# A change to a kernel

A Trainium2 kernel in Tile for eight cores. Each change is traced through the code before it is run; then its result is given, and at the end why.

## The inputs

From the reference program:

~~~python
kernel_name = 'mk_xattn_seq_d1_seqx_r2_7e8176'
_drawn_inputs = setup_float32
def setup_float32(seed: int=0):
    np.random.seed(seed)
    _w = jnp.asarray
    def _rec_inputs():
        import jax
        import jax.numpy as jnp
        _rk = jax.random.key(0)
        x = -0.000125 + 0.9999 * jax.random.normal(jax.random.fold_in(_rk, 1), (16, 100, 512), jnp.float32)
        _lenS = 100 - jax.random.randint(jax.random.fold_in(_rk, 7), (16,), 0, max(1, 100 // 4) + 1, jnp.int32)
        _lenS2 = 722 - jax.random.randint(jax.random.fold_in(_rk, 8), (16,), 0, max(1, 722 // 4) + 1, jnp.int32)
        _ctx_512P = jax.random.normal(jax.random.fold_in(_rk, 11), (16, 16, 256), jnp.float32)
        _ctx_512c = jax.random.dirichlet(jax.random.fold_in(_rk, 511), 0.3 * jnp.ones((16,), jnp.float32), (16, 722))
        _ctx_512t = jnp.einsum('bsk,bkd->bsd', _ctx_512c, _ctx_512P)
        _ctx_512t = _ctx_512t * jax.lax.rsqrt(jnp.mean(jnp.square(_ctx_512t)) + 1e-12) * 0.953939
        ctx_512 = 0.000227908 + 0.99994 * (_ctx_512t + 0.3 * jax.random.normal(jax.random.fold_in(_rk, 611), (16, 722, 256), jnp.float32))
        return (x, ctx_512)
    x, ctx_512 = _rec_inputs()
    def _L0_xattn_setup():
        import jax, jax.numpy as jnp
        import numpy as np
        B, T, E = (8, 2048, 512)
        M, L = (128, 256)
        EPS = 1e-06
        key = jax.random.key(0)
        ks = jax.random.split(key, 5)
        return {'emb': jax.random.normal(ks[0], (B, T, E), dtype=jnp.float32), 'latent': jax.random.normal(ks[1], (B, M, L), dtype=jnp.float32), 'Wq': jax.random.normal(ks[2], (E, E), dtype=jnp.float32) * (1.0 / np.sqrt(E)), 'bq': jnp.zeros((E,), dtype=jnp.float32), 'Wk': jax.random.normal(ks[3], (L, E), dtype=jnp.float32) * (1.0 / np.sqrt(L)), 'bk': jnp.zeros((E,), dtype=jnp.float32), 'Wv': jax.random.normal(ks[4], (L, E), dtype=jnp.float32) * (1.0 / np.sqrt(L)), 'bv': jnp.zeros((E,), dtype=jnp.float32), 'gamma': jnp.ones((E,), dtype=jnp.float32), 'beta': jnp.zeros((E,), dtype=jnp.float32)}
    _L0_xattn_all = _L0_xattn_setup()
    _L0_xattn_in = {k: v for k, v in _L0_xattn_all.items() if k in ('Wq', 'bq', 'Wk', 'bk', 'Wv', 'bv', 'gamma', 'beta')}
    del _L0_xattn_all
    return {'x': x, 'ctx_512': ctx_512, 'L0_xattn_Wq': _L0_xattn_in['Wq'], 'L0_xattn_bq': _L0_xattn_in['bq'], 'L0_xattn_Wk': _L0_xattn_in['Wk'], 'L0_xattn_bk': _L0_xattn_in['bk'], 'L0_xattn_Wv': _L0_xattn_in['Wv'], 'L0_xattn_bv': _L0_xattn_in['bv'], 'L0_xattn_gamma': _L0_xattn_in['gamma'], 'L0_xattn_beta': _L0_xattn_in['beta']}
def setup_float32(seed=0):
    import zlib
    import numpy as np
    out = dict(_drawn_inputs(seed))
    spreads = {'L0_xattn_bq': (0.0, 0.1),
     'L0_xattn_bk': (0.0, 0.1),
     'L0_xattn_bv': (0.0, 0.1),
     'L0_xattn_gamma': (1.0, 0.2),
     'L0_xattn_beta': (0.0, 0.1)}
    factors = {}
    for name, (base, spread) in spreads.items():
        noise = np.random.default_rng([zlib.crc32(name.encode()), seed]).standard_normal(out[name].shape)
        drawn = base * np.exp(spread * noise) if base else spread * noise
        out[name] = jnp.asarray(drawn.astype(out[name].dtype))
    for name, factor in factors.items():
        out[name] = (out[name] * factor).astype(out[name].dtype)
    return out
def setup_inputs():
    return {k: jnp.asarray(v).astype(jnp.bfloat16) for k, v in setup_float32(0).items()}
~~~

## The kernel

This version passes the check below.

~~~python
import math
from contextlib import ExitStack
import concourse.tile as tile
from concourse import bass, mybir
from concourse.libnrt import PhysicalAddress, logical_to_physical_core_id
from concourse.replica_groups import get_dma_mask_from_physical
FP32 = mybir.dt.float32
BF16 = mybir.dt.bfloat16
AF = mybir.ActivationFunctionType
ALU = mybir.AluOpType
AX = mybir.AxisListType
ET = mybir.EngineType
T, E, L, M, NB = 100, 512, 256, 722, 2
NJ = 6
P = 121
FULL = 120
SCALE = 1.0 / math.sqrt(E)
EPS = 1e-6
def input_shard_spec():
    return {
        "x": (("core_a", "core_b", "hbm"), None, None),
        "ctx_512": (("core_a", "core_b", "hbm"), None, None),
    }
def _phys_of(logical):
    return PhysicalAddress.from_phys(logical_to_physical_core_id(logical))
def kernel(tc: tile.TileContext, ins: dict, outs: list) -> None:
    nc = tc.nc
    with ExitStack() as st:
        _body(nc, tc, ins, outs, st)
def _body(nc, tc, ins, outs, st):
    x, ctx = ins["x"], ins["ctx_512"]
    wq, wk, wv = ins["L0_xattn_Wq"], ins["L0_xattn_Wk"], ins["L0_xattn_Wv"]
    bq, bk, bv = ins["L0_xattn_bq"], ins["L0_xattn_bk"], ins["L0_xattn_bv"]
    gamma, beta = ins["L0_xattn_gamma"], ins["L0_xattn_beta"]
    out = outs[0]
    PS = bass.MemoryType.PSUM
    H = E // 2
    sb = st.enter_context(tc.tile_pool(name="sb", bufs=1))
    ps_t = st.enter_context(tc.tile_pool(name="ps_t", bufs=2, space=PS))
    ps_a = st.enter_context(tc.tile_pool(name="ps_a", bufs=2, space=PS))
    ps_b = st.enter_context(tc.tile_pool(name="ps_b", bufs=2, space=PS))
    ps_y = st.enter_context(tc.tile_pool(name="ps_y", bufs=2, space=PS))
    x_n = sb.tile([T, NB, E], BF16, name="x_n")
    wq_n = [sb.tile([128, 4, 256], BF16, name=f"wq_n{h}") for h in range(2)]
    wk_n = sb.tile([128, 2, E], BF16, name="wk_n")
    wv_n = sb.tile([128, 3, E], BF16, name="wv_n")
    ctx_n = [sb.tile([128, NJ, L], BF16, name=f"ctx_n{b}") for b in range(NB)]
    bq_c = sb.tile([128, 2, 2], BF16, name="bq_c")
    bk_c = sb.tile([128, 2, 2], BF16, name="bk_c")
    gam = sb.tile([T, E], BF16, name="gam")
    bet = sb.tile([T, E], BF16, name="bet")
    ident = sb.tile([128, 128], BF16, name="ident")
    ones = sb.tile([128, 128], BF16, name="ones")
    inv128 = sb.tile([128, 128], BF16, name="inv128")
    junk = sb.tile([128, E], BF16, name="junk")
    gath = [sb.tile([T, 8, E], BF16, name=f"gath{b}") for b in range(NB)]
    coll = st.enter_context(tc.collective(replica_groups=[list(range(8))], shared_outs=[g[:, 1:8, :] for g in gath], sems=8))
    with tc.manual_schedule():
        nc.scalar.preload_act_table_set("natural_log_exp_and_others")
        nc.scalar.dma_start(out=bq_c[:], in_=bq[:].rearrange("(h p i) -> p h i", h=2, i=2))
        nc.scalar.dma_start(out=bk_c[:], in_=bk[:].rearrange("(h p i) -> p h i", h=2, i=2))
        nc.sync.dma_start(out=x_n[:], in_=x.rearrange("b t e -> t b e"))
        nc.vector.memset(ones[:], 1.0)
        nc.vector.memset(wv_n[:, 2, :], 0.0)
        nc.gpsimd.dma_start(out=wv_n[0:1, 2, :], in_=bv[:].rearrange("(o f) -> o f", o=1))
        nc.gpsimd.memset(ident[:], 0.0)
        nc.gpsimd.affine_select(out=ident[:], in_=ident[:], compare_op=ALU.not_equal, fill=1.0,
                                base=0, pattern=[[-1, 128]], channel_multiplier=1)
        nc.vector.memset(inv128[:], 1.0 / 128)
        for b in range(NB):
            nc.vector.memset(ctx_n[b][96:128, 2:NJ, :], 0.0)
        def load_wq(h):
            nc.sync.dma_start(out=wq_n[h][:], in_=wq[:, 256 * h:256 * (h + 1)].rearrange("(k p) f -> p k f", p=128))
        load_wq(0)
        nc.sync.dma_start(out=wk_n[:], in_=wk.rearrange("(c p) f -> p c f", p=128))
        load_wq(1)
        def load_ctx(b, lo, hi):
            nc.sync.dma_start(out=ctx_n[b][0:FULL, lo:hi, :],
                              in_=ctx[b, 0:FULL * NJ, :].rearrange("(p j) l -> p j l", j=NJ)[:, lo:hi, :])
        def load_ctx_rest(b, eng):
            eng.dma_start(out=ctx_n[b][FULL:P, 0:2, :],
                          in_=ctx[b, FULL * NJ:M, :].rearrange("(p j) l -> p j l", p=1))
        load_ctx(0, 0, 3)
        nc.sync.dma_start(out=wv_n[:, 0:2, :], in_=wv.rearrange("(c p) f -> p c f", p=128))
        load_ctx(0, 3, NJ)
        load_ctx_rest(0, nc.gpsimd)
        load_ctx_rest(1, nc.gpsimd)
        load_ctx(1, 0, NJ)
        nc.sync.dma_start(out=gam[:], in_=gamma[:].partition_broadcast(T))
        nc.sync.dma_start(out=bet[:], in_=beta[:].partition_broadcast(T))
        wu = ps_y.tile([128, 512], FP32, name="y")
        def warm(n, dst):
            for i in range(n):
                nc.tensor.matmul(dst[:].rearrange("p (a b) -> p a b", b=128), ones[:],
                                 ones[:].unsqueeze(1).to_broadcast([128, 4, 128]), start=True, stop=True)
        warm(5, wu)
        xT = sb.tile([128, 4, NB, T], BF16, name="xT")
        nms = sb.tile([T, NB], FP32, name="nms")
        x_c = sb.tile([T, NB, E], BF16, name="x_c")
        for b in range(NB):
            pt = ps_t.tile([128, 4, T], BF16, name="pt")
            for k in range(4):
                nc.tensor.transpose(pt[:, k, :], x_n[:, b, k * 128:(k + 1) * 128], ident[:T, :T])
            nc.vector.tensor_copy(xT[:, :, b, :], pt[:])
            nc.scalar.activation(junk[:T], x_n[:, b, :], AF.Copy, scale=-1.0 / E, accum_out=nms[:, b:b + 1])
        for b in range(NB):
            nc.vector.tensor_scalar(x_c[:, b, :], x_n[:, b, :], nms[:, b:b + 1], None, ALU.add)
        qT = sb.tile([128, 4, NB * T], BF16, name="qT")
        pms = {}
        def q_mm(c):
            h, i = divmod(c, 2)
            pool = ps_a if h == 0 else ps_b
            pms[c] = pool.tile([128, NB * T], FP32, name="pa" if h == 0 else "pb")
            for bs in ([slice(0, 1), slice(1, 2)] if h == 0 else [slice(0, 2)]):
                for k in range(4):
                    nc.tensor.matmul(pms[c][:, bs.start * T:bs.stop * T], wq_n[h][:, k, i::2], xT[:, k, bs, :],
                                     start=(k == 0), stop=(k == 3))
            if i == 0:
                nc.vector.tensor_scalar(qT[:, c, :], pms[c][:], bq_c[:, h, i:i + 1], None, ALU.add)
            else:
                nc.scalar.activation(qT[:, c, :], pms[c][:], AF.Identity, bias=bq_c[:, h, i:i + 1])
        cT = [sb.tile([128, 2, NJ, P], BF16, name=f"cT{b}") for b in range(NB)]
        w = [sb.tile([P, NJ, T], BF16, name=f"w{b}") for b in range(NB)]
        wn = [sb.tile([P, NJ, T], BF16, name=f"wn{b}") for b in range(NB)]
        nmx = [sb.tile([P, NJ], FP32, name=f"nmx{b}") for b in range(NB)]
        sm = [sb.tile([P, NJ], FP32, name=f"sm{b}") for b in range(NB)]
        rs = [sb.tile([P, NJ], FP32, name=f"rs{b}") for b in range(NB)]
        wcT = [sb.tile([128, 3, T], BF16, name=f"wcT{b}") for b in range(NB)]
        ss = [sb.tile([T, 2], FP32, name=f"ss{b}") for b in range(NB)]
        sse = [sb.tile([T, 1], FP32, name=f"sse{b}") for b in range(NB)]
        lnv = [sb.tile([T, 1], FP32, name=f"lnv{b}") for b in range(NB)]
        rstd = [sb.tile([T, 1], FP32, name=f"rstd{b}") for b in range(NB)]
        yg = [sb.tile([T, E], BF16, name=f"yg{b}") for b in range(NB)]
        ys, pws, scs = {}, {}, {}
        def ctx_T(b, h, eng):
            pt = ps_t.tile([128, 2, 3, 122], BF16, name="pt")
            hs = slice(3 * h, 3 * h + 3)
            for l in range(2):
                for i in range(3):
                    nc.tensor.transpose(pt[:, l, i, :P], ctx_n[b][:P, 3 * h + i, l * 128:(l + 1) * 128], ident[:P, :P])
            if eng is nc.scalar:
                nc.scalar.copy(cT[b][:, :, hs, :], pt[:, :, :, :P])
            else:
                eng.tensor_copy(cT[b][:, :, hs, :], pt[:, :, :, :P])
        def scores(b, h):
            alt = (b, h) == (1, 0)
            sc = (ps_y if alt else ps_b).tile([P, 3, T], FP32, name="y" if alt else "pb")
            scs[b, h] = sc
            tsl = slice(b * T, (b + 1) * T)
            for l in range(2):
                for i in range(3):
                    nc.tensor.matmul(sc[:, i, :], cT[b][:, l, 3 * h + i, :], qpT[:, l, tsl],
                                     start=(i == 0 and l == 0), stop=False)
            nc.tensor.matmul(sc[:], inv128[:, :P], cb[:, tsl].unsqueeze(1).to_broadcast([128, 3, T]),
                             start=False, stop=True)
        def smax(b, h):
            nc.vector.tensor_reduce(nmx[b][:, 3 * h:3 * h + 3], scs[b, h][:], AX.X, ALU.max, negate=True)
        def sexp(b, h):
            for i in range(3):
                j = 3 * h + i
                nc.scalar.activation(w[b][:, j, :], scs[b, h][:, i, :], AF.Exp, bias=nmx[b][:, j:j + 1],
                                     accum_out=sm[b][:, j:j + 1])
        def recip(b, h):
            hs = slice(3 * h, 3 * h + 3)
            nc.vector.reciprocal(rs[b][:, hs], sm[b][:, hs])
        def snorm(b, h, eng):
            hs = slice(3 * h, 3 * h + 3)
            eng.tensor_tensor(wn[b][:, hs, :], w[b][:, hs, :], rs[b][:, hs].unsqueeze(2).to_broadcast([P, 3, T]),
                              ALU.mult)
        def wctx(b, h):
            if h == 0:
                pws[b, 0] = ps_a.tile([128, T], FP32, name="pa")
                pws[b, 1] = ps_a.tile([128, 2, T], FP32, name="pa")
            for i in range(3):
                j = 3 * h + i
                k = P if j < 2 else FULL
                for l in (1, 2, 0):
                    lhs = ctx_n[b][:k, j, l * 128:(l + 1) * 128] if l < 2 else ones[:k, :128]
                    dst = pws[b, 0][:] if l == 0 else pws[b, 1][:, l - 1, :]
                    nc.tensor.matmul(dst, lhs, wn[b][:k, j, :], start=(j == 0 and l < 2), stop=(j == NJ - 1 and l != 1))
        def y_alloc(b):
            for e in range(2):
                ys[b, e] = (ps_y if b == 0 else ps_t).tile([128, E], FP32, name="y" if b == 0 else "pt")
        def y_res(b):
            if b == 0:
                y_alloc(b)
            for e in range(2):
                nc.tensor.matmul(ys[b, e][:T, :H], ident[:T, :T], x_c[:, b, e * H:(e + 1) * H], start=True, stop=False)
        def evict_w(b):
            if b == 0:
                nc.vector.tensor_copy(wcT[b][:, 1:3, :], pws[b, 1][:])
                nc.vector.tensor_copy(wcT[b][:, 0, :], pws[b, 0][:])
            else:
                nc.scalar.copy(wcT[b][:, 1:3, :], pws[b, 1][:])
                nc.scalar.copy(wcT[b][:, 0, :], pws[b, 0][:])
        def y_val(b):
            for e in range(2):
                es = slice(e * H, (e + 1) * H)
                for l in (1, 2, 0):
                    nc.tensor.matmul(ys[b, e][:T, :H], wcT[b][:, l, :], wv_c[:, l, es], start=False, stop=(l == 0))
        def sq(b, e):
            nc.scalar.activation(junk[:T, :H], ys[b, e][:T, :H], AF.Square, scale=1.0 / math.sqrt(E),
                                 accum_out=ss[b][:, e:e + 1])
        def ygm(b, e):
            nc.vector.tensor_tensor(yg[b][:, e * H:(e + 1) * H], ys[b, e][:T, :H], gam[:, e * H:(e + 1) * H], ALU.mult)
        def sse_(b):
            nc.vector.tensor_scalar(sse[b][:], ss[b][:, 0:1], EPS, None, ALU.add)
        def rstd_(b):
            nc.scalar.activation(lnv[b][:], ss[b][:, 1:2], AF.Ln, bias=sse[b][:])
            nc.scalar.activation(rstd[b][:], lnv[b][:], AF.Exp, scale=-0.5)
        def ln_out(b):
            for e in range(2):
                es = slice(e * H, (e + 1) * H)
                nc.vector.scalar_tensor_tensor(gath[b][:, 0, es], yg[b][:, es], rstd[b][:], bet[:, es], ALU.mult, ALU.add)
        qpT = sb.tile([128, 2, NB * T], BF16, name="qpT")
        cb = sb.tile([128, NB * T], BF16, name="cb")
        wvs = sb.tile([128, 3], FP32, name="wvs")
        wv_c = sb.tile([128, 3, E], BF16, name="wv_c")
        def rowsum_v(c):
            nc.vector.tensor_scalar(wv_c[:, c, :], wv_n[:, c, :], -1.0 / E, None, ALU.mult, ALU.add,
                                    accum_out=wvs[:, c:c + 1])
        q_mm(0)
        q_mm(1)
        rowsum_v(2)
        wkT = sb.tile([128, 4, 2, 128], BF16, name="wkT")
        for h in range(2):
            pt = ps_t.tile([128, 2, 2, 128], BF16, name="pt")
            for i in range(2):
                for l in range(2):
                    nc.tensor.transpose(pt[:, i, l, :], wk_n[:, l, 256 * h + i:256 * (h + 1):2], ident[:])
            if h == 0:
                nc.vector.tensor_copy(wkT[:, 0:2, :, :], pt[:])
            else:
                nc.scalar.copy(wkT[:, 2:4, :, :], pt[:])
        q_mm(2)
        q_mm(3)
        pq = [ps_a.tile([128, NB * T], FP32, name="pa") for l in range(2)]
        def qp_mm(c):
            for l in range(2):
                nc.tensor.matmul(pq[l][:], wkT[:, c, l, :], qT[:, c, :], start=(c == 0), stop=(c == 3))
        pc = ps_y.tile([128, NB * T], FP32, name="y")
        def pc_mm(c):
            h, i = divmod(c, 2)
            nc.tensor.matmul(pc[:], bk_c[:, h, i:i + 1].to_broadcast([128, 128]), qT[:, c, :],
                             start=(c == 0), stop=(c == 3))
        rowsum_v(1)
        ctx_T(0, 0, nc.vector)
        qp_mm(0)
        qp_mm(1)
        qp_mm(2)
        qp_mm(3)
        for c in range(4):
            pc_mm(c)
        nc.scalar.mul(qpT[:, 0, :], pq[0][:], SCALE)
        nc.vector.tensor_scalar(qpT[:, 1, :], pq[1][:], SCALE, None, ALU.mult)
        nc.scalar.mul(cb[:], pc[:], SCALE)
        rowsum_v(0)
        for c in (2, 1, 0):
            nc.gpsimd.tensor_tensor(wv_c[:, c, :], wv_n[:, c, :], wvs[:, c:c + 1].to_broadcast([128, E]), ALU.add)
        for l in range(2):
            pt = ps_t.tile([128, 3, 122], BF16, name="pt")
            for i in range(3):
                nc.tensor.transpose(pt[:, i, :P], ctx_n[0][:P, 3 + i, l * 128:(l + 1) * 128], ident[:P, :P])
            if l == 0:
                nc.vector.tensor_copy(cT[0][:, l, 3:6, :], pt[:, :, :P])
            else:
                nc.scalar.copy(cT[0][:, l, 3:6, :], pt[:, :, :P])
        scores(0, 0)
        smax(0, 0)
        sexp(0, 0)
        ctx_T(1, 0, nc.vector)
        scores(0, 1)
        smax(0, 1)
        sexp(0, 1)
        ctx_T(1, 1, nc.vector)
        scores(1, 0)
        recip(0, 0)
        smax(1, 0)
        sexp(1, 0)
        snorm(0, 0, nc.vector)
        scores(1, 1)
        wctx(0, 0)
        recip(0, 1)
        snorm(0, 1, nc.vector)
        smax(1, 1)
        sexp(1, 1)
        y_alloc(1)
        wctx(0, 1)
        recip(1, 0)
        snorm(1, 0, nc.gpsimd)
        evict_w(0)
        y_res(0)
        y_val(0)
        wctx(1, 0)
        recip(1, 1)
        snorm(1, 1, nc.vector)
        wctx(1, 1)
        sq(0, 0)
        sq(0, 1)
        ygm(0, 0)
        sse_(0)
        ygm(0, 1)
        rstd_(0)
        evict_w(1)
        ln_out(0)
        y_res(1)
        y_val(1)
        sq(1, 0)
        ygm(1, 0)
        sse_(1)
        sq(1, 1)
        rstd_(1)
        ygm(1, 1)
        ln_out(1)
    out_v = out[:, :, :].rearrange("(r b) t e -> b t r e", b=NB)
    pieces = [(0, slice(0, H)), (0, slice(H, E)), (1, slice(0, H)), (1, slice(H, E))]
    for arm in tc.SwitchCoreId([ET.Pool, ET.SP], n=128):
        rank = arm.logical % 8
        pa = [_phys_of(arm.logical - rank + r) for r in range(8)]
        if rank == 0:
            coll.wait_entry_barrier(synchronizes=[])
            n = [bin(get_dma_mask_from_physical(p.phys, arm.pa.phys)).count("1") for p in pa]
            for i, (b, es) in enumerate(pieces):
                if i % 2 == 0:
                    nc.sync.dma_start(out=out_v[b, :, 0, :], in_=gath[b][:, 0, :])
                for g in range(2):
                    lo, hi = (1, 4) if g == 0 else (4, 8)
                    coll.wait_inc(coll.sems[2 * i + g], sum(n[lo:hi]), acquire=[gath[b][:, lo:hi, es]])
                    nc.sync.dma_start(out=out_v[b, :, lo:hi, es], in_=gath[b][:, lo:hi, es])
        else:
            g = 0 if rank < 4 else 1
            for i, (b, es) in enumerate(pieces):
                coll.remote_dma(gath[b][:, rank, es], gath[b][:, 0, es], remote_sem=coll.sems[2 * i + g],
                                pid=pa[0].pnc, routing_id=pa[0].rid,
                                dma_engine_mask=get_dma_mask_from_physical(arm.pa.phys, pa[0].phys))
~~~

## The check

Each version is built for the chip and then run in the instruction-level simulator with its race detector on. The run must end, and the outputs must be finite and agree with the reference within bounds. A version can fail by a data race, a semaphore race, a deadlock, NaN or inf, wrong values, a read of memory that it has not written, or a refusal by the build. The simulator fills memory that was never written with NaN and refuses most reads of bytes that still belong to an earlier tile. Tile gives a tile its slot at its first write; tiles of one tag take their slots in the order in which the code first writes them, while other ready work may be reordered; a deadlock over slots is found when the kernel is built. The race detector takes semaphore waits and drains, with what follows from them, as order. Queue order serves between TensorE's matmuls and transposes, except in the row-tile case below; on another engine it does not order a compute instruction's write after an earlier compute instruction's read, whatever the distance. It also counts as data races, when nothing orders them, two engines on one PSUM bank and 32-partition quadrant, reads included; two matmuls from different row tiles of one tiling mode into one bank and quadrant; and two Pool instructions in which different Q7 cores both read or both write the same 16 partitions, the cores being counted from each operand's start partition. A wait on an engine's compute instruction covers its earlier compute instructions. Most reads of SBUF or PSUM bytes last written under another tensor's name are refused, padding included.

## Change 1, to the kernel above

~~~diff
--- before.py
+++ after.py
@@ -160,19 +160,19 @@
                 j = 3 * h + i
                 nc.scalar.activation(w[b][:, j, :], scs[b, h][:, i, :], AF.Exp, bias=nmx[b][:, j:j + 1],
                                      accum_out=sm[b][:, j:j + 1])
-        def recip(b, h):
-            hs = slice(3 * h, 3 * h + 3)
-            nc.vector.reciprocal(rs[b][:, hs], sm[b][:, hs])
-        def snorm(b, h, eng):
-            hs = slice(3 * h, 3 * h + 3)
-            eng.tensor_tensor(wn[b][:, hs, :], w[b][:, hs, :], rs[b][:, hs].unsqueeze(2).to_broadcast([P, 3, T]),
-                              ALU.mult)
-        def wctx(b, h):
-            if h == 0:
+        def recip(b, lo, hi):
+            nc.vector.reciprocal(rs[b][:, lo:hi], sm[b][:, lo:hi])
+        def snorm(b, lo, hi, eng):
+            if hi - lo == 1:
+                eng.tensor_scalar(wn[b][:, lo, :], w[b][:, lo, :], rs[b][:, lo:hi], None, ALU.mult)
+            else:
+                eng.tensor_tensor(wn[b][:, lo:hi, :], w[b][:, lo:hi, :],
+                                  rs[b][:, lo:hi].unsqueeze(2).to_broadcast([P, hi - lo, T]), ALU.mult)
+        def wctx(b, lo, hi):
+            if lo == 0:
                 pws[b, 0] = ps_a.tile([128, T], FP32, name="pa")
                 pws[b, 1] = ps_a.tile([128, 2, T], FP32, name="pa")
-            for i in range(3):
-                j = 3 * h + i
+            for j in range(lo, hi):
                 k = P if j < 2 else FULL
                 for l in (1, 2, 0):
                     lhs = ctx_n[b][:k, j, l * 128:(l + 1) * 128] if l < 2 else ones[:k, :128]
@@ -274,27 +274,33 @@
         sexp(0, 1)
         ctx_T(1, 1, nc.vector)
         scores(1, 0)
-        recip(0, 0)
+        recip(0, 0, 3)
         smax(1, 0)
         sexp(1, 0)
-        snorm(0, 0, nc.vector)
+        snorm(0, 0, 3, nc.vector)
         scores(1, 1)
-        wctx(0, 0)
-        recip(0, 1)
-        snorm(0, 1, nc.vector)
+        wctx(0, 0, 3)
+        recip(0, 3, 5)
         smax(1, 1)
         sexp(1, 1)
+        snorm(0, 3, 5, nc.vector)
+        recip(0, 5, 6)
         y_alloc(1)
-        wctx(0, 1)
-        recip(1, 0)
-        snorm(1, 0, nc.gpsimd)
+        wctx(0, 3, 5)
+        snorm(0, 5, 6, nc.vector)
+        wctx(0, 5, 6)
+        recip(1, 0, 3)
+        snorm(1, 0, 3, nc.gpsimd)
         evict_w(0)
         y_res(0)
         y_val(0)
-        wctx(1, 0)
-        recip(1, 1)
-        snorm(1, 1, nc.vector)
-        wctx(1, 1)
+        recip(1, 3, 5)
+        wctx(1, 0, 3)
+        snorm(1, 3, 5, nc.vector)
+        recip(1, 5, 6)
+        wctx(1, 3, 5)
+        snorm(1, 5, 6, nc.vector)
+        wctx(1, 5, 6)
         sq(0, 0)
         sq(0, 1)
         ygm(0, 0)
~~~

### Trace

1. Hunk list.
   - Hunk 1a: `recip(b, lo, hi)` now slices `rs[b][:, lo:hi]` and `sm[b][:, lo:hi]`.
   - Hunk 1b: `snorm(b, lo, hi, eng)` uses `tensor_scalar` for a width of one, else `tensor_tensor` on `[P, hi - lo, T]`; it touches `wn`, `w` and `rs`.
   - Hunk 1c: `wctx(b, lo, hi)` allocates two `pa` tiles when `lo == 0` and loops `for j in range(lo, hi)`.
   - Hunk 2: calls become (0,3), (3,5), (5,6). For b=0, `smax(1, 1)` and `sexp(1, 1)` now precede the second `snorm`. For b=1, `recip(1, 3, 5)` precedes `wctx(1, 0, 3)`.
   - No pool, tag, shape of a tile or semaphore is altered.

2. Names and arity. Could a call with the old signature survive? The calls to `recip`, `snorm` and `wctx` all lie in hunk 2: recip (0,0,3), (0,3,5), (0,5,6), (1,0,3), (1,3,5), (1,5,6). `snorm` has the same six with an engine, and `wctx` the same six without one. No printed line elsewhere calls them. In `wctx` the lines kept below the loop header use `j`, `k` and `l` only; the removed `h` and `i` are not named there.

3. Column coverage. NJ is 6. For each b the ranges 0..2, 3..4 and 5 give every j once, for `rs`, for `wn` and for the matmuls. Before each `wctx(b, lo, hi)` the code holds a `snorm` over the same range: (0,0,3) then wctx; (0,3,5) after `sexp(1, 1)`, then wctx(0,3,5); (0,5,6) directly before wctx(0,5,6). For b=1 the Pool `snorm(1, 0, 3, nc.gpsimd)` precedes wctx(1,0,3), then (3,5) and (5,6) follow suit. No column of `wn` is read before it is written.

4. Is `sm` written before each `recip`? `sexp(0, 1)` writes `sm[0][:, 3]`, 4 and 5 through `accum_out=sm[b][:, j:j + 1]`, well above `recip(0, 3, 5)`. `sexp(1, 0)` precedes `recip(1, 0, 3)`. `sexp(1, 1)` is above `recip(1, 3, 5)` and `recip(1, 5, 6)`. All are cross-engine dependencies on named tiles, recorded in code order and given semaphores.

5. The new operand: `eng.tensor_scalar(wn[b][:, lo, :], w[b][:, lo, :], rs[b][:, lo:hi], None, ALU.mult)` with lo=5. Input is bf16 `[121, 100]`, output bf16 `[121, 100]`, scalar fp32 `[121, 1]`, all in SBUF from partition 0. The Trainium skill, VectorE page, lets a [P, 1] scalar be read at its own dtype, here fp32. Both width-one calls pass `nc.vector`, so Pool never gets this form. The value is w times rs per row, the same product as the broadcast multiply.

6. Same-engine read after write. `recip(0, 5, 6)` writes `rs[0][:, 5]`, and `snorm(0, 5, 6, nc.vector)` reads it as the pointer scalar with no Vector instruction between. The same VectorE page warns that the drain does not make exactly this pattern safe; a semaphore does. Is one there? Both accesses are through the tile `rs[0]`, so the dependency is tracked as a RAW edge, and no critical section surrounds it; a wait is generated. The same holds for `recip(1, 5, 6)`, which additionally has `snorm(1, 3, 5)` before it.
   The hang of two Vector instructions needs an input pair in different quadrants; `w` and `rs` both start at partition 0, so there is none.

7. Accumulation groups in `pa`. `wctx(0, 0, 3)`, j=0: l=1 goes to `pws[0, 1][:, 0, :]` with start true, clearing that bank's bits. l=2 goes to columns 100..199 of the same bank with start false, so clear bits make it overwrite. l=0 goes to `pws[0, 0]`, another bank, with start true.
   Middle trip j=3, the first of (3,5): start is false for all l, so it adds. Last trip j=5 in (5,6): start false, stop true for l=2 and l=0.
   Does anything clear those bits between the split calls? From wctx(0,0,3) to wctx(0,5,6) the printed TensorE work is these matmuls alone; `y_alloc(1)` issues nothing. For b=1, likewise nothing on TensorE lies between its three calls. Since `range` preserves j's order, the sums match the earlier ones.

8. Rows. k is 121 for j<2 and 120 otherwise. The width-one column writes 121 rows of `wn[:, 5, :]`, while the matmul reads 120. The reads of `w[:, 5, :]` take 121 rows, all written by `sexp` over `[P, T]`. No unwritten byte is reached.

9. Slots of `pa`. The first writes come in order: two for q_mm, two for `pq`, then `pws[0, 1]`, `pws[0, 0]`, then `pws[1, 1]`, `pws[1, 0]`. The last pair need `evict_w(0)` done with the b=0 pair. `evict_w(0)` stands after `wctx(0, 5, 6)` and before `wctx(1, 0, 3)`, so the release precedes the need in code order; no cycle arises. The new early `recip(1, 3, 5)` sits on Vector behind `evict_w(0)` and waits only for ACT's `sexp(1, 1)`, whose own needs (`smax(1, 1)`, `scores(1, 1)`) are earlier.

10. Slots of `pb` and `y`. `scores(1, 1)` is unmoved and takes the slot of `scs[0, 0]`, whose readers `smax(0, 0)` and `sexp(0, 0)` are earlier. `ys[0, e]` are first written in `y_res(0)`, after the readers of `pc` and of the alternate `scs[1, 0]`. `ys[1, e]` are first written in `y_res(1)`, with the `pt` readers all before it.

11. Could Vector now wait on something that waits on it? The Vector order for b=0 is recip(0,3,5), smax(1,1), snorm(0,3,5), recip(0,5,6), snorm(0,5,6), recip(1,0,3), evict_w(0). smax(1,1) needs `scores(1, 1)`, issued on TensorE ahead of `wctx(0, 0, 3)`. evict_w(0) needs wctx(0,5,6), which needs snorm(0,5,6), earlier in Vector's own queue. Every edge points backwards in the code, so the queues drain.

12. Overlap of the split pieces. TensorE may read `wn[0][:, 3:5, :]` while Vector writes `wn[0][:, 5, :]`: these bytes are disjoint. Vector may write `rs[1][:, 3:5]` while Pool reads `rs[1][:, 0:3]`: disjoint too. PSUM: `smax(1, 1)` on Vector and `sexp(1, 1)` on ACT share `scs[1, 1]`'s bank, but each `sexp` takes `nmx` as bias, written by that `smax`. `evict_w(0)` reads banks that TensorE has finished by RAW, and rewrites only after release. Pool's `snorm(1, 0, 3)` keeps its shape and start partition 0, so the mapping of cores to partitions is unchanged.

13. Weighing. No fault was found. The riskiest new access is the read of `rs[0][:, 5:6]` as a pointer scalar right after `nc.vector.reciprocal(rs[b][:, lo:hi], sm[b][:, lo:hi])`; it is closed by both lines naming the tile `rs[b]`, which gives the tracked dependency and its wait. The forecast is that the kernel builds, ends and agrees with the reference.

Verdict before the run: it passes the check (chance of passing: 95 in 100).

### Result

The version passed the check.

## Why change 1 passed

A near version read memory that it had not written, or went out of bounds:

~~~text
concourse.bass_interp.WorkerFailure: Worker process crashed during simulation: 1 (exit code 1), 2 (exit code 1), 3 (exit code 1), 4 (exit code 1), 5 (exit code 1), 6 (exit code 1), 7 (exit code 1), 8 (exit code 1)
Worker 1 raised RuntimeError: Attempt to read data for sbuf tensor wn0_186 (id: 31) accessed memory that's uninitialized
(The other workers' errors are in this exception's `raised`, and on stderr.)
~~~

From that version to this one:

~~~diff
--- before.py
+++ after.py
@@ -169,10 +169,9 @@
                 eng.tensor_tensor(wn[b][:, lo:hi, :], w[b][:, lo:hi, :],
                                   rs[b][:, lo:hi].unsqueeze(2).to_broadcast([P, hi - lo, T]), ALU.mult)
-        def wctx(b, h):
-            if h == 0:
+        def wctx(b, lo, hi):
+            if lo == 0:
                 pws[b, 0] = ps_a.tile([128, T], FP32, name="pa")
                 pws[b, 1] = ps_a.tile([128, 2, T], FP32, name="pa")
-            for i in range(3):
-                j = 3 * h + i
+            for j in range(lo, hi):
                 k = P if j < 2 else FULL
                 for l in (1, 2, 0):
@@ -281,5 +280,5 @@
         snorm(0, 0, 3, nc.vector)
         scores(1, 1)
-        wctx(0, 0)
+        wctx(0, 0, 3)
         recip(0, 3, 5)
         smax(1, 1)
@@ -288,6 +287,7 @@
         recip(0, 5, 6)
         y_alloc(1)
-        wctx(0, 1)
+        wctx(0, 3, 5)
         snorm(0, 5, 6, nc.vector)
+        wctx(0, 5, 6)
         recip(1, 0, 3)
         snorm(1, 0, 3, nc.gpsimd)
@@ -296,9 +296,10 @@
         y_val(0)
         recip(1, 3, 5)
-        wctx(1, 0)
+        wctx(1, 0, 3)
         snorm(1, 3, 5, nc.vector)
         recip(1, 5, 6)
+        wctx(1, 3, 5)
         snorm(1, 5, 6, nc.vector)
-        wctx(1, 1)
+        wctx(1, 5, 6)
         sq(0, 0)
         sq(0, 1)
~~~

Splitting the second half of each batch's normalisation means a reader of three columns can now come before the last column is written. Easiest to break was `wctx` for batch 0, columns 3 to 5.

Here `snorm(0, 3, 5, nc.vector)` writes columns 3 and 4 of `wn[0]`, `wctx(0, 3, 5)` reads those two, `snorm(0, 5, 6, nc.vector)` writes column 5, and `wctx(0, 5, 6)` reads it. The line that keeps it right is `for j in range(lo, hi):`, with calls cut at the same bounds as the normalisation.

The near version kept `for i in range(3):` with `j = 3 * h + i`, so `wctx(0, 1)` read columns 3, 4 and 5. It stood before `snorm(0, 5, 6, nc.vector)`, so column 5 had no writer yet. The message names `wn0_186` as uninitialized, which fits that read. The instruction is not named, but only `wctx` reads `wn[0]`, and `wctx(0, 0)` reads columns 0 to 2, which `snorm(0, 0, 3, nc.vector)` has already written, so this call is the one. Its `wctx(1, 1)` came after both later pieces for batch 1 and had no such gap.

The rule comes from the check and the message: memory that a core writes itself must be written, in code order, before a matmul reads it. Tile's dependencies follow the traced order, so they cannot make an earlier read wait for a later write.

The trace in hindsight. Step 3 decided it: it matched the ranges (0,3), (3,5) and (5,6) of every `snorm` against the `wctx` that follows, which is exactly the order the near version breaks. Step 7 recounted the start and stop flags over the split calls, and step 11 the Vector order. The pass agrees with step 6's reading that the `rs[0]` write followed by its read as a pointer scalar carries a tracked dependency; on a chip this is not run.

To carry over. When a producer is split into smaller column ranges, list for each consumer call the columns its loop reads, and check that every one has been written above that call; a consumer still looping over the old range reads the late piece too early if it stands above that piece's writer.
